# A change to a kernel

A Trainium2 kernel in Tile for eight cores. Each change is traced through the code before it is run; then its result is given, and at the end why.

## The inputs

From the reference program:

~~~python
kernel_name = 'mk_flamingo_gated_d1_seqx_r4_15021d'
~~~

The reference program's inputs, by name, type and shape, before any split over the cores:

~~~text
x: bfloat16 [4, 512, 512]
ctx_2048: bfloat16 [4, 512, 512]
g_xattn: bfloat16 [1]
g_ffn: bfloat16 [1]
L0_ffn_gamma: bfloat16 [512]
L0_ffn_beta: bfloat16 [512]
L0_ffn_mu: bfloat16 [512, 16, 128]
L0_ffn_scale: bfloat16 [1]
L0_ffn_W1: bfloat16 [16, 512, 128]
L0_ffn_b1: bfloat16 [16, 128]
L0_ffn_W2: bfloat16 [16, 128, 512]
L0_ffn_b2: bfloat16 [16, 512]
~~~

## The kernel

This version passes the check below.

~~~python
import concourse.tile as tile
from concourse import mybir
from concourse.libnrt import (
    PhysicalAddress,
    get_dma_mask_from_physical,
    logical_to_physical_core_id,
)
from concourse.masks import make_identity
BF = mybir.dt.bfloat16
F32 = mybir.dt.float32
ALU = mybir.AluOpType
ACT = mybir.ActivationFunctionType
AX = mybir.AxisListType
ENG = mybir.EngineType
MESH = ("core_a", "core_b")
EPS = 1e-5
EXP_SAFE = 30.0
MAGIC_FLOOR = 24576.0
def input_shard_spec():
    return {
        "x": (MESH, "hbm", None),
        "ctx_2048": (MESH, "hbm", None),
        "L0_ffn_mu": (None, ("hbm",) + MESH, None),
        "L0_ffn_W1": ("hbm", None, None),
        "L0_ffn_b1": ("hbm", None),
        "L0_ffn_W2": ("hbm", None, None),
        "L0_ffn_b2": ("hbm", None),
    }
def route(arm, rank):
    chip = arm.logical - arm.logical % 8
    phys = logical_to_physical_core_id(chip + rank, arm.node_id_4)
    pa = PhysicalAddress.from_phys(phys)
    mask = get_dma_mask_from_physical(arm.pa.phys, phys)
    return dict(pid=pa.pnc, routing_id=pa.rid, dma_engine_mask=mask)
def fallback(tc, k):
    nc = tc.nc
    V, S, G, T = nc.vector, nc.scalar, nc.gpsimd, nc.tensor
    pp, ptp = k["pp"], k["ptp"]
    EA, EB, XW, W2, b2b, mu, ident = (k[n] for n in ("EA", "EB", "XW", "W2", "b2b", "mu", "ident"))
    hT, so, b1, x1 = (k[n] for n in ("hT", "so", "b1", "x1"))
    o = k["out"][:].rearrange("b n d -> (b n d)").rearrange("(r p t d) -> p r t d", r=8, p=128, t=2)
    with tc.sbuf_pool(name="fb", bufs=1) as fp:
        idf = fp.tile([128, 128], F32, name="idf")
        V.tensor_copy(idf[:], ident[:])
        L = fp.tile([128, 4, 1024], F32, name="L")
        nmx = fp.tile([128, 4], F32, name="nmx")
        sm = fp.tile([128, 4], F32, name="fsm")
        rns = [k["rn"][:, 0:1], k["rn"][:, 1:2], k["rnp"][:, 0:1], k["rnp"][:, 1:2]]
        for nt in range(4):
            for g in range(2):
                pl = pp.tile([128, 512], F32, name="fpl", tag="ps")
                for c in range(4):
                    T.matmul(pl[:], k["lhs"](nt, c), mu[:, 2 * g : 2 * g + 2, c], start=c == 0, stop=c == 3)
                V.tensor_scalar(L[:, nt, g * 512 : (g + 1) * 512], pl[:], rns[nt], None, ALU.mult)
            V.tensor_reduce(nmx[:, nt : nt + 1], L[:, nt], AX.X, ALU.max, negate=True)
            S.activation(EA[:, nt], L[:, nt], ACT.Exp, bias=nmx[:, nt : nt + 1], accum_out=sm[:, nt : nt + 1])
        for s in range(8):
            pt = ptp.tile([128, 512], BF, name="fpt", tag="pt")
            for nt in range(4):
                T.transpose(pt[:, nt * 128 : (nt + 1) * 128], EA[:, nt, s * 128 : (s + 1) * 128], ident[:])
            V.tensor_copy(EB[:, s], pt[:])
        for s in range(8):
            pl = pp.tile([128, 512], F32, name="fpl2", tag="ps")
            for nt in range(4):
                T.transpose(pl[:, nt * 128 : (nt + 1) * 128], L[:, nt, s * 128 : (s + 1) * 128], idf[:])
            cm = fp.tile([128, 1], F32, name=f"cm{s}")
            V.tensor_reduce(cm[:], pl[:], AX.X, ALU.max, negate=True)
            es = fp.tile([128, 512], BF, name=f"es{s}")
            S.activation(es[:], pl[:], ACT.Exp, bias=cm[:])
            pt = ptp.tile([128, 512], BF, name="fpt2", tag="pt")
            for nt in range(4):
                T.transpose(pt[:, nt * 128 : (nt + 1) * 128], es[:, nt * 128 : (nt + 1) * 128], ident[:])
            V.tensor_copy(EA[:, :, s * 128 : (s + 1) * 128], pt[:].rearrange("p (a b) -> p a b", b=128))
        for e in range(8):
            ph = pp.tile([128, 130], F32, name="fph", tag="ps")
            for nt in range(4):
                T.matmul(ph[:, 0:129], EA[:, nt, e * 128 : (e + 1) * 128], XW[:, nt, e, 0:129], start=nt == 0, stop=nt == 3)
            rc = fp.tile([128, 1], F32, name=f"rc{e}")
            V.reciprocal(rc[:], ph[:, 128:129])
            hs = fp.tile([128, 128], BF, name=f"fhs{e}")
            V.tensor_scalar(hs[:], ph[:, 0:128], rc[:], None, ALU.mult)
            pt = ptp.tile([128, 128], BF, name="fpt3", tag="pt")
            T.transpose(pt[:], hs[:], ident[:])
            S.activation(hT[:, e], pt[:], ACT.Gelu, bias=b1[:, e : e + 1])
            po = pp.tile([128, 512], F32, name="fpo", tag="ps")
            T.matmul(po[:], hT[:, e], W2[:, e], start=True, stop=True)
            V.tensor_tensor(so[:, e], po[:], b2b[:, e], ALU.add)
        pay = fp.tile([128, 2, 1028], F32, name="pay")
        for t in range(2):
            V.tensor_copy(pay[:, t, 0:512], x1[:, t])
            for q in range(2):
                nt = 2 * q + t
                pc = pp.tile([128, 512], F32, name="fpc", tag="ps")
                for s in range(8):
                    T.matmul(pc[:], EB[:, s, nt * 128 : (nt + 1) * 128], so[:, s], start=s == 0, stop=s == 7)
                V.tensor_copy(pay[:, t, 512 + 256 * q : 768 + 256 * q].bitcast(BF), pc[:])
                V.tensor_copy(pay[:, t, 1024 + 2 * q : 1025 + 2 * q], nmx[:, nt : nt + 1])
                V.tensor_copy(pay[:, t, 1025 + 2 * q : 1026 + 2 * q], sm[:, nt : nt + 1])
        allp = fp.tile([128, 8, 1028], F32, name="allp")
        w = fp.tile([128, 6], F32, name="w")
        for t in range(2):
            with tc.collective(replica_groups=[list(range(8))], shared_outs=[allp[:]], sems=1) as cc:
                n = cc.remote_dma_broadcast_einops(allp[:], pay[:, t], remote_sem=cc.sems[0], repeat="R p f -> S p R f")
                cc.wait_inc(cc.sems[0], n, acquire=[allp[:]])
            for r in range(8):
                sides = [(r, 0), (r ^ 1, 1)]
                st = [allp[:, a, 1024 + 2 * q : 1026 + 2 * q] for a, q in sides]
                V.tensor_tensor(w[:, 0:1], st[0][:, 0:1], st[1][:, 0:1], ALU.min)
                for i in range(2):
                    S.activation(w[:, 1 + i : 2 + i], st[i][:, 0:1], ACT.Exp, scale=-1.0, bias=w[:, 0:1])
                V.tensor_scalar(w[:, 3:4], st[0][:, 1:2], w[:, 1:2], None, ALU.mult)
                V.scalar_tensor_tensor(w[:, 4:5], st[1][:, 1:2], w[:, 2:3], w[:, 3:4], ALU.mult, ALU.add)
                V.reciprocal(w[:, 5:6], w[:, 4:5])
                V.tensor_scalar(w[:, 5:6], w[:, 5:6], k["th"][:, 1:2], None, ALU.mult)
                V.tensor_scalar(w[:, 1:3], w[:, 1:3], w[:, 5:6], None, ALU.mult)
                y = fp.tile([128, 512], BF, name=f"fy{r % 4}", tag=f"fy{r % 4}")
                x_ = allp[:, r, 0:512]
                for i, (a, q) in enumerate(sides):
                    u = allp[:, a, 512 + 256 * q : 768 + 256 * q].bitcast(BF)
                    V.scalar_tensor_tensor(x_ if i == 0 else y[:], u, w[:, 1 + i : 2 + i], x_, ALU.mult, ALU.add)
                G.dma_start(out=o[:, r, t], in_=y[:])
def kernel(tc: tile.TileContext, ins: dict, outs: list) -> None:
    nc = tc.nc
    x_d, ctx_d = ins["x"], ins["ctx_2048"]
    mu_d = ins["L0_ffn_mu"]
    out = outs[0]
    order = tc.manual_schedule(engines={ENG.PE, ENG.Activation, ENG.DVE, ENG.Pool})
    V, S, G, T = nc.vector, nc.scalar, nc.gpsimd, nc.tensor
    with (
        tc.sbuf_pool(name="const", bufs=1) as cp,
        tc.psum_pool(name="ps", bufs=5) as pp,
        tc.psum_pool(name="pt", bufs=3) as ptp,
    ):
        flag = cp.tile([1, 1], mybir.dt.int32, name="flag")
        x1 = cp.tile([128, 2, 512], F32, name="x1")
        rn = cp.tile([128, 2], F32, name="rn")
        b1 = cp.tile([128, 8], F32, name="b1")
        th = cp.tile([128, 2], F32, name="th")
        EA = cp.tile([128, 4, 1024], BF, name="EA")
        EB = cp.tile([128, 8, 512], BF, name="EB")
        hT = cp.tile([128, 8, 128], BF, name="hT")
        so = cp.tile([128, 8, 512], BF, name="so")
        with tc.sbuf_pool(name="wk", bufs=1) as wp, order:
            wTs = cp.tile([128, 4, 256], BF, name="wTs")
            wT = cp.tile([128, 2, 4, 256], BF, name="wT")
            e1s = cp.tile([128, 514], F32, name="e1s")
            e1r = cp.tile([128, 514], F32, name="e1r")
            snd = [cp.tile([128, 130], F32, name=f"snd{t}") for t in range(4)]
            rcv = [cp.tile([128, 130], F32, name=f"rcv{t}") for t in range(4)]
            yout = [cp.tile([128, 256], BF, name=f"yout{i}") for i in range(4)]
            gat = [cp.tile([128, 8, 256], BF, name=f"gat{i}") for i in range(4)]
            warm = wp.tile([128, 4], F32, name="warm")
            V.memset(warm[:], 0.0)
            ctx_sb = wp.tile([128, 2, 512], BF, name="ctx_sb")
            x_sb = cp.tile([128, 2, 512], BF, name="x_sb")
            cv = ctx_d[0].rearrange("(nb p) k -> p nb k", p=128)
            nc.sync.dma_start(out=ctx_sb[:, 0], in_=cv[:, 0])
            nc.scalar.dma_start(out=ctx_sb[:, 1], in_=cv[:, 1])
            nc.sync.dma_start(out=x_sb[:], in_=x_d[0].rearrange("(p t) d -> p t d", t=2))
            S.activation(warm[:, 0:1], warm[:, 1:2], ACT.Tanh)
            sc3 = cp.tile([128, 3], BF, name="sc3")
            for i, k in enumerate(("g_xattn", "g_ffn", "L0_ffn_scale")):
                G.dma_start(out=sc3[:, i : i + 1], in_=ins[k][:].partition_broadcast(128))
            mq = cp.tile([128, 4, 256], BF, name="mq")
            mu = cp.tile([128, 4, 4, 256], BF, name="mu")
            nc.sync.dma_start(out=mq[:], in_=mu_d[:].rearrange("(p c) e s -> p c (e s)", p=128))
            gam = cp.tile([128, 512], BF, name="gam")
            bet = cp.tile([128, 512], BF, name="bet")
            nc.sync.dma_start(out=gam[:], in_=ins["L0_ffn_gamma"][:].partition_broadcast(128))
            nc.sync.dma_start(out=bet[:], in_=ins["L0_ffn_beta"][:].partition_broadcast(128))
            b1r = wp.tile([8, 128], BF, name="b1r")
            nc.sync.dma_start(out=b1r[:], in_=ins["L0_ffn_b1"][:])
            W1 = cp.tile([128, 8, 4, 128], BF, name="W1")
            for g in range(2):
                eg = slice(4 * g, 4 * g + 4)
                nc.sync.dma_start(out=W1[:, eg], in_=ins["L0_ffn_W1"][eg].rearrange("e (p c) h -> p e c h", p=128))
            W2 = cp.tile([128, 8, 512], BF, name="W2")
            b2b = cp.tile([128, 8, 512], BF, name="b2b")
            ident = cp.tile([128, 128], BF, name="ident")
            make_identity(nc, ident[:])
            nhalf = cp.tile([128, 8], F32, name="nhalf")
            G.memset(nhalf[:], -0.5)
            ones = cp.tile([128, 128], BF, name="ones")
            G.memset(ones[:], 1.0)
            XW = cp.tile([128, 4, 8, 132], BF, name="XW")
            G.memset(XW[:, :, :, 128:129], 1.0)
            def rsqrt(o, i):
                G.tensor_tensor(o, i, nhalf[:, 0 : i.shape[-1]], ALU.pow)
            with tc.collective(
                replica_groups=[list(range(8))],
                shared_outs=[wT[:], mu[:], e1r[:]] + [t_[:] for t_ in rcv + gat],
                sems=12,
            ) as cc:
                amw = wp.tile([128, 8], BF, name="amw")
                for nb in range(2):
                    V.tensor_reduce(amw[:, 4 * nb : 4 * nb + 4], ctx_sb[:, nb].rearrange("p (b k) -> p b k", k=128), AX.X, ALU.max, apply_absolute_value=True)
                pa = ptp.tile([8, 128], BF, name="pa", tag="pt")
                T.transpose(pa[:], amw[:], ident[:])
                sm = wp.tile([128, 2], F32, name="sm")
                nm = wp.tile([128, 2], F32, name="nm")
                vs = wp.tile([128, 2], F32, name="vs")
                rs = wp.tile([128, 2], F32, name="rs")
                scr = wp.tile([128, 512], BF, name="scr")
                xc = wp.tile([128, 2, 512], F32, name="xc")
                xcb = xc[:].rearrange("p a (b k) -> p (a b) k", k=128)
                am = wp.tile([128, 8], F32, name="am")
                saf = wp.tile([128, 8], F32, name="saf")
                scx = wp.tile([128, 8], F32, name="scx")
                dqx = wp.tile([128, 8], F32, name="dqx")
                qx = wp.tile([128, 8, 128], F32, name="qx")
                px = wp.tile([128, 8, 128], F32, name="px")
                wx = wp.tile([128, 8, 128], F32, name="wx")
                rx = wp.tile([128, 8, 128], BF, name="rx")
                dgx = wp.tile([128, 8, 128], BF, name="dgx")
                xT = wp.tile([128, 4, 256], BF, name="xT")
                def x_sum(t):
                    S.activation(scr[:], x_sb[:, t], ACT.Copy, accum_out=sm[:, t : t + 1])
                def x_mean(t):
                    V.tensor_scalar(nm[:, t : t + 1], sm[:, t : t + 1], -1.0 / 512, None, ALU.mult)
                def x_center(t):
                    S.activation(xc[:, t], x_sb[:, t], ACT.Identity, bias=nm[:, t : t + 1])
                def x_var(t):
                    S.activation(scr[:], x_sb[:, t], ACT.Square, bias=nm[:, t : t + 1], accum_out=vs[:, t : t + 1])
                def x_rstd(t):
                    V.tensor_scalar(rs[:, t : t + 1], vs[:, t : t + 1], 1.0 / 512, EPS, ALU.mult, ALU.add)
                    rsqrt(rs[:, t : t + 1], rs[:, t : t + 1])
                def x_max(t):
                    sl = slice(t * 4, t * 4 + 4)
                    V.tensor_reduce(am[:, sl], xcb[:, sl], AX.X, ALU.max, apply_absolute_value=True)
                def x_scale(t):
                    sl = slice(t * 4, t * 4 + 4)
                    V.tensor_scalar(saf[:, sl], am[:, sl], rs[:, t : t + 1], 1e-4, ALU.mult, ALU.max)
                    V.reciprocal(scx[:, sl], saf[:, sl])
                    V.tensor_scalar(scx[:, sl], scx[:, sl], rs[:, t : t + 1], 448.0, ALU.mult, ALU.mult)
                    V.tensor_scalar(dqx[:, sl], saf[:, sl], 1.0 / 448.0, None, ALU.mult)
                def x_q(t):
                    sl = slice(t * 4, t * 4 + 4)
                    V.tensor_tensor(qx[:, sl], xcb[:, sl], scx[:, sl].unsqueeze(2).to_broadcast([128, 4, 128]), ALU.mult)
                def x_p(t):
                    sl = slice(t * 4, t * 4 + 4)
                    S.activation(px[:, sl], qx[:, sl], ACT.Abs, scale=1048576.0)
                def x_round_a(t):
                    sl = slice(t * 4, t * 4 + 4)
                    V.scalar_tensor_tensor(wx[:, sl], px[:, sl], MAGIC_FLOOR, qx[:, sl], ALU.max, ALU.add)
                def x_round_b(t):
                    sl = slice(t * 4, t * 4 + 4)
                    V.scalar_tensor_tensor(rx[:, sl], px[:, sl], MAGIC_FLOOR, wx[:, sl], ALU.max, ALU.subtract)
                def x_diag(t, lo=0, hi=4):
                    for i in range(t * 4 + lo, t * 4 + hi):
                        G.tensor_scalar(dgx[:, i], ident[:], dqx[:, i : i + 1], None, ALU.mult)
                def x_flip(t):
                    pt = pp.tile([128, 4, 128], F32, name="ptx", tag="ps")
                    for kb in range(4):
                        T.matmul(pt[:, kb], rx[:, t * 4 + kb], dgx[:, t * 4 + kb], start=True, stop=True)
                    S.activation(xT[:, :, t * 128 : (t + 1) * 128], pt[:], ACT.Copy)
                x_sum(0)
                musq = wp.tile([128, 4, 256], BF, name="musq")
                def mu_sq(*cs):
                    for c in cs:
                        G.tensor_tensor(musq[:, c], mq[:, c], mq[:, c], ALU.mult)
                mu_sq(0, 1)
                amc = wp.tile([8, 1], BF, name="amc")
                V.tensor_reduce(amc[:], pa[:], AX.X, ALU.max)
                pb = pp.tile([128, 8], F32, name="pb", tag="ps")
                T.matmul(pb[:], amc[:].to_broadcast([8, 128]), ident[0:8, 0:8], start=True, stop=True)
                x_mean(0)
                x_center(0)
                safw = wp.tile([128, 8], F32, name="safw")
                V.tensor_scalar(safw[:], pb[:], 1e-6, None, ALU.max)
                scw = wp.tile([128, 8], F32, name="scw")
                V.reciprocal(scw[:], safw[:])
                V.tensor_scalar(scw[:], scw[:], 448.0, None, ALU.mult)
                qw = wp.tile([128, 2, 512], F32, name="qw")
                pw = wp.tile([128, 2, 512], F32, name="pw")
                ww = wp.tile([128, 2, 512], F32, name="ww")
                rw = wp.tile([128, 2, 512], BF, name="rw")
                for kb in range(4):
                    sl = slice(kb * 128, (kb + 1) * 128)
                    V.tensor_scalar(qw[:, 0, sl], ctx_sb[:, 0, sl], scw[:, kb : kb + 1], None, ALU.mult)
                for kb in range(4):
                    sl = slice(kb * 128, (kb + 1) * 128)
                    S.activation(qw[:, 1, sl], ctx_sb[:, 1, sl], ACT.Copy, scale=scw[:, 4 + kb : 5 + kb])
                    if kb == 1:
                        S.activation(pw[:, 0], qw[:, 0], ACT.Abs, scale=1048576.0)
                S.activation(pw[:, 1], qw[:, 1], ACT.Abs, scale=1048576.0)
                S.activation(th[:], sc3[:, 0:2], ACT.Tanh)
                x_var(0)
                mu_sq(2, 3)
                x_max(0)
                dqw = wp.tile([128, 8], F32, name="dqw")
                pn = pp.tile([128, 2], F32, name="pn", tag="ps")
                rmu = wp.tile([128, 2], F32, name="rmu")
                ptw0 = ptp.tile([128, 4, 128], BF, name="ptw0", tag="pt")
                ptw1 = [pp.tile([128, 2, 128], BF, name=f"ptw1{h}", tag="ps") for h in range(2)]
                ptw = [[ptw0[:, kb] for kb in range(4)], [ptw1[kb // 2][:, kb % 2] for kb in range(4)]]
                wTv = wTs[:].rearrange("p a (b k) -> p a b k", k=128)
                def w_flip(nb):
                    for kb in range(4):
                        T.transpose(ptw[nb][kb], rw[:, nb, kb * 128 : (kb + 1) * 128], ident[:])
                def w_out(nb, lo, hi):
                    for kb in range(lo, hi):
                        S.activation(wTv[:, kb, nb], ptw[nb][kb], ACT.Copy, scale=dqw[:, 4 * nb + kb : 4 * nb + kb + 1])
                def keep_warm(n):
                    pw_ = pp.tile([128, 512], F32, name="pw_", tag="ps")
                    for i in range(n):
                        T.matmul(pw_[:], ident[:], x_sb[:, 0], start=i == 0, stop=i == n - 1)
                V.scalar_tensor_tensor(ww[:, 0], pw[:, 0], MAGIC_FLOOR, qw[:, 0], ALU.max, ALU.add)
                V.scalar_tensor_tensor(rw[:, 0], pw[:, 0], MAGIC_FLOOR, ww[:, 0], ALU.max, ALU.subtract)
                for s in range(2):
                    for c in range(4):
                        T.matmul(pn[:, s : s + 1], musq[:, c, s * 128 : (s + 1) * 128], ones[:, 0:1], start=c == 0, stop=c == 3)
                w_flip(0)
                V.tensor_scalar(rmu[:], pn[:], 1e-24, None, ALU.max)
                rsqrt(rmu[:], rmu[:])
                V.tensor_scalar(dqw[:], safw[:], th[:, 0:1], 1.0 / 448.0, ALU.mult, ALU.mult)
                V.scalar_tensor_tensor(ww[:, 1], pw[:, 1], MAGIC_FLOOR, qw[:, 1], ALU.max, ALU.add)
                w_out(0, 0, 4)
                x_rstd(0)
                V.scalar_tensor_tensor(rw[:, 1], pw[:, 1], MAGIC_FLOOR, ww[:, 1], ALU.max, ALU.subtract)
                w_flip(1)
                keep_warm(7)
                x_scale(0)
                x_diag(0, 0, 1)
                V.tensor_tensor(wTv[:, 0:2, 1], ptw1[0][:], dqw[:, 4:6].unsqueeze(2).to_broadcast([128, 2, 128]), ALU.mult)
                w_out(1, 2, 4)
                x_sum(1)
                for arm in tc.SwitchCoreId([ENG.Pool], n=128):
                    r = arm.logical % 8
                    for to in (r ^ 1, r):
                        cc.remote_dma(wT[:, r % 2], wTs[:], remote_sem=cc.sems[1], **route(arm, to))
                x_q(0)
                x_p(0)
                x_diag(0, 1, 4)
                x_mean(1)
                x_center(1)
                x_var(1)
                rhl = wp.tile([128, 2, 2], BF, name="rhl")
                V.tensor_copy(rhl[:, 0], rmu[:])
                V.tensor_tensor(rhl[:, 1], rmu[:], rhl[:, 0], ALU.subtract)
                x_round_a(0)
                x_round_b(0)
                x_rstd(1)
                rmb = wp.tile([128, 256], F32, name="rmb")
                pr = pp.tile([128, 2, 128], F32, name="pr", tag="ps")
                for j in range(2):
                    for k in range(2):
                        T.matmul(pr[:, j], rhl[:, k, j : j + 1].to_broadcast([128, 128]), ident[:], start=k == 0, stop=k == 1)
                S.activation(rmb[:], pr[:].rearrange("p a b -> p (a b)"), ACT.Copy)
                x_flip(0)
                keep_warm(2)
                for c in range(4):
                    G.tensor_tensor(mq[:, c], mq[:, c], rmb[:], ALU.mult)
                x_max(1)
                for arm in tc.SwitchCoreId([ENG.Pool], n=128):
                    r = arm.logical % 8
                    for to in (r ^ 4, r ^ 6, r ^ 2, r):
                        cc.remote_dma(mu[:, r // 2], mq[:], remote_sem=cc.sems[10], **route(arm, to))
                x_scale(1)
                x_q(1)
                x_p(1)
                x_diag(1, 0, 2)
                cc.wait_inc(cc.sems[1], 32, acquire=[wT[:]])
                st2 = wp.tile([128, 2, 6], F32, name="st2")
                mv2 = wp.tile([128, 2, 2], F32, name="mv2")
                r2 = wp.tile([128, 2], F32, name="r2")
                ssq = wp.tile([128, 2], F32, name="ssq")
                junk = wp.tile([128, 512], BF, name="junk")
                xg = wp.tile([128, 2, 512], F32, name="xg")
                xl = cp.tile([128, 2, 512], BF, name="xl")
                e1v = e1s[:, 0:512].bitcast(BF).rearrange("p (c n) -> p c n", c=4)
                pms = {}
                def attend(t):
                    pm = pp.tile([128, 512], F32, name="pm", tag="ps")
                    pms[t] = pm
                    T.matmul(pm[:], ident[:], x_sb[:, t], start=True, stop=False)
                    for kb in range(4):
                        T.matmul(pm[:], xT[:, kb, t * 128 : (t + 1) * 128], wT[:, :, kb], start=False, stop=kb == 3)
                def ln_a(t):
                    pm = pms[t]
                    V.bn_stats(st2[:, t], pm[:])
                    V.bn_aggr(mv2[:, t], st2[:, t])
                    V.tensor_scalar(r2[:, t : t + 1], mv2[:, t, 1:2], 1.0 + EPS, EPS * EPS, ALU.mult, ALU.add)
                    rsqrt(r2[:, t : t + 1], r2[:, t : t + 1])
                    V.scalar_tensor_tensor(xg[:, t], pm[:], mv2[:, t, 0:1], gam[:], ALU.subtract, ALU.mult)
                    S.activation(x1[:, t], pm[:], ACT.Copy)
                def ln_b(t):
                    V.scalar_tensor_tensor(xl[:, t], xg[:, t], r2[:, t : t + 1], bet[:], ALU.mult, ALU.add)
                    if t == 0:
                        x_round_a(1)
                        x_round_b(1)
                    pt = ptp.tile([128, 4, 128], BF, name="ptn", tag="pt")
                    for c in range(4):
                        T.transpose(pt[:, c], xl[:, t, c::4], ident[:])
                    if t == 0:
                        S.activation(e1v[:, :, 0:128], pt[:], ACT.Copy)
                    else:
                        V.tensor_copy(e1v[:, :, 128:256], pt[:])
                    S.activation(junk[:], xl[:, t], ACT.Square, accum_out=ssq[:, t : t + 1])
                def ln_c(t):
                    V.tensor_scalar(rn[:, t : t + 1], ssq[:, t : t + 1], 1e-24, None, ALU.max)
                    rsqrt(rn[:, t : t + 1], rn[:, t : t + 1])
                    V.tensor_scalar(rn[:, t : t + 1], rn[:, t : t + 1], sc3[:, 2:3], None, ALU.mult)
                attend(0)
                keep_warm(13)
                late = wT[:, 0, 0, 0:1]
                V.tensor_copy(W2[:, 0, 0:1], late)
                V.tensor_copy(b2b[:, 0, 0:1], late)
                nc.sync.dma_start(out=W2[:], in_=ins["L0_ffn_W2"][:].rearrange("e p d -> p e d"))
                nc.sync.dma_start(out=b2b[:], in_=ins["L0_ffn_b2"][:].partition_broadcast(128))
                ln_a(0)
                x_diag(1, 2, 4)
                ln_b(0)
                pb1 = ptp.tile([128, 8], BF, name="pb1", tag="pt")
                T.transpose(pb1[:], b1r[:], ident[0:8, 0:8])
                rsum2 = wp.tile([128, 4, 2], F32, name="rsum2")
                rsum = cp.tile([128, 4], F32, name="rsum")
                e1w = e1r[:, 0:512].bitcast(BF).rearrange("p (c n) -> p c n", c=4)
                rnp = e1r[:, 512:514]
                def lhs(nt, c):
                    return (e1v, e1w)[nt // 2][:, c, (nt % 2) * 128 : (nt % 2 + 1) * 128]
                def proj(nt, gs=(0, 1)):
                    for g in gs:
                        px_ = pp.tile([128, 4, 128], F32, name="pxw", tag="ps")
                        for c in range(4):
                            T.matmul(px_[:], lhs(nt, c), W1[:, g * 4 : g * 4 + 4, c], start=c == 0, stop=c == 3)
                        o_ = XW[:, nt, g * 4 : g * 4 + 4, 0:128]
                        if g == 1 or nt < 2:
                            S.activation(o_, px_[:], ACT.Copy)
                        else:
                            V.tensor_copy(o_, px_[:])
                def logits(nt, midway=None):
                    sc = rn[:, nt : nt + 1] if nt < 2 else rnp[:, nt - 2 : nt - 1]
                    for g in range(2):
                        pl = pp.tile([128, 512], F32, name="pl", tag="ps")
                        for c in range(4):
                            T.matmul(pl[:], lhs(nt, c), mu[:, 2 * g : 2 * g + 2, c], start=c == 0, stop=c == 3)
                            if g == 1 and c == 1 and midway:
                                midway()
                        S.activation(EA[:, nt, g * 512 : (g + 1) * 512], pl[:], ACT.Exp, scale=sc, accum_out=rsum2[:, nt, g : g + 1])
                def flip(s):
                    pt = ptp.tile([128, 512], BF, name="ptE", tag="pt")
                    for nt in range(4):
                        T.transpose(pt[:, nt * 128 : (nt + 1) * 128], EA[:, nt, s * 128 : (s + 1) * 128], ident[:])
                    if s in (2, 3, 4, 5):
                        S.activation(EB[:, s], pt[:], ACT.Copy)
                    else:
                        V.tensor_copy(EB[:, s], pt[:])
                x_flip(1)
                proj(0, (0,))
                attend(1)
                ln_c(0)
                proj(0, (1,))
                ln_a(1)
                cc.wait_inc(cc.sems[10], 48, acquire=[mu[:]])
                logits(0, lambda: ln_b(1))
                ln_c(1)
                V.tensor_copy(e1s[:, 512:514], rn[:])
                for arm in tc.SwitchCoreId([ENG.Pool], n=128):
                    r = arm.logical % 8
                    cc.remote_dma(e1r[:], e1s[:], remote_sem=cc.sems[0], **route(arm, r ^ 1))
                V.tensor_copy(b1[:], pb1[:])
                sq = wp.tile([1, 1], F32, name="sq")
                V.tensor_tensor(sq[:], sc3[0:1, 2:3], sc3[0:1, 2:3], ALU.mult)
                V.tensor_scalar(flag[:], sq[:], EXP_SAFE * EXP_SAFE, None, ALU.is_gt)
                proj(1)
                logits(1)
                cc.wait_inc(cc.sems[0], 16, acquire=[e1r[:]])
                logits(2)
                logits(3)
                S.activation(warm[:, 2:3], warm[:, 1:2], ACT.Gelu)
                V.tensor_tensor(rsum[:], rsum2[:, :, 0], rsum2[:, :, 1], ALU.add)
                V.tensor_copy(snd[0][:, 128:130], rsum[:, 2:4])
                hs = wp.tile([128, 8, 128], BF, name="hs")
                rcs = wp.tile([128, 8], F32, name="rcs")
                def hid_a(k):
                    ph = pp.tile([128, 2, 130], F32, name="ph", tag="ps")
                    for j in range(2):
                        e = 2 * k + j
                        for nt in range(4):
                            T.matmul(ph[:, j, 0:129], EA[:, nt, e * 128 : (e + 1) * 128], XW[:, nt, e, 0:129], start=nt == 0, stop=nt == 3)
                    V.reciprocal(rcs[:, 2 * k : 2 * k + 2], ph[:, :, 128])
                    for j in range(2):
                        e = 2 * k + j
                        V.tensor_scalar(hs[:, e], ph[:, j, 0:128], rcs[:, e : e + 1], None, ALU.mult)
                def hid_b(k):
                    pt = ptp.tile([128, 2, 128], BF, name="pth", tag="pt")
                    for j in range(2):
                        e = 2 * k + j
                        T.transpose(pt[:, j], hs[:, e], ident[:])
                    for j in range(2):
                        e = 2 * k + j
                        S.activation(hT[:, e], pt[:, j], ACT.Gelu, bias=b1[:, e : e + 1])
                def slot_out(e):
                    po = pp.tile([128, 512], F32, name="po", tag="ps")
                    T.matmul(po[:], hT[:, e], W2[:, e], start=True, stop=True)
                    if e in (1, 3, 5):
                        S.activation(so[:, e], po[:], ACT.Copy)
                        G.tensor_tensor(so[:, e], so[:, e], b2b[:, e], ALU.add)
                    else:
                        V.tensor_tensor(so[:, e], po[:], b2b[:, e], ALU.add)
                proj(2, (0,))
                proj(3, (0,))
                flip(0)
                flip(1)
                hid_a(0)
                hid_a(1)
                proj(2, (1,))
                hid_b(0)
                proj(3, (1,))
                hid_b(1)
                flip(2)
                flip(3)
                slot_out(1)
                hid_a(2)
                slot_out(0)
                hid_a(3)
                flip(4)
                flip(5)
                slot_out(3)
                hid_b(2)
                slot_out(2)
                flip(6)
                hid_b(3)
                flip(7)
                slot_out(5)
                slot_out(4)
                slot_out(6)
                slot_out(7)
                def combine(nt, lo=0, hi=512):
                    pc = pp.tile([128, hi - lo], F32, name="pc", tag="ps")
                    for s in range(8):
                        T.matmul(pc[:], EB[:, s, nt * 128 : (nt + 1) * 128], so[:, s, lo:hi], start=s == 0, stop=s == 7)
                    return pc
                den = wp.tile([128, 2], F32, name="den")
                z = wp.tile([128, 2, 512], F32, name="z")
                o = out[:].rearrange("b n d -> (b n d)").rearrange("(r p t d) -> p r t d", r=8, p=128, t=2)
                def send(dst, srcs, sem, local, arm, to):
                    way = route(arm, to)
                    cc.remote_dma(dst, srcs, remote_sem=cc.sems[sem], local_sem=cc.sems[local], **way)
                    return bin(way["dma_engine_mask"]).count("1")
                def give(i):
                    pc = combine(2 + i // 2, (i % 2) * 256, (i % 2) * 256 + 256)
                    S.activation(snd[i][:, 0:128].bitcast(BF), pc[:], ACT.Copy)
                    n = 130 if i == 0 else 128
                    for arm in tc.SwitchCoreId([ENG.Pool], n=128):
                        r = arm.logical % 8
                        cc.remote_dma(rcv[i][:, 0:n], snd[i][:, 0:n], remote_sem=cc.sems[2 + i], **route(arm, r ^ 1))
                def take(i):
                    t, sl = i // 2, slice((i % 2) * 256, (i % 2) * 256 + 256)
                    cc.wait_inc(cc.sems[2 + i], 16, acquire=[rcv[i][:]])
                    if i == 0:
                        V.tensor_tensor(den[:], rsum[:, 0:2], rcv[0][:, 128:130], ALU.add)
                        V.reciprocal(den[:], den[:])
                        V.tensor_scalar(den[:], den[:], th[:, 1:2], None, ALU.mult)
                    V.scalar_tensor_tensor(z[:, t, sl], rcv[i][:, 0:128].bitcast(BF), den[:, t : t + 1], x1[:, t, sl], ALU.mult, ALU.add)
                def finish(i):
                    t, sl = i // 2, slice((i % 2) * 256, (i % 2) * 256 + 256)
                    pc = combine(t, sl.start, sl.stop)
                    V.scalar_tensor_tensor(yout[i][:], pc[:], den[:, t : t + 1], z[:, t, sl], ALU.mult, ALU.add)
                def ship(*js):
                    for arm in tc.SwitchCoreId([ENG.Pool], n=128):
                        r = arm.logical % 8
                        if r:
                            for i in js:
                                send(gat[i][:, r], yout[i][:], 6 + i, 11, arm, 0)
                give(0)
                give(1)
                give(2)
                take(0)
                finish(0)
                take(1)
                finish(1)
                ship(0, 1)
                give(3)
                take(2)
                finish(2)
                take(3)
                finish(3)
                for arm in tc.SwitchCoreId([ENG.Pool, ENG.SP], n=128):
                    r = arm.logical % 8
                    for i in range(4):
                        part = o[:, :, i // 2, (i % 2) * 256 : (i % 2) * 256 + 256]
                        if r == 0:
                            nc.sync.dma_start(out=part[:, 0], in_=yout[i][:])
                            cc.wait_inc(cc.sems[6 + i], 3 * 16 + 4 * 8, acquire=[gat[i][:]])
                            nc.sync.dma_start(out=part[:, 1:8], in_=gat[i][:, 1:8])
                        elif i >= 2:
                            n = send(gat[i][:, r], yout[i][:], 6 + i, 11, arm, 0)
                    if r:
                        cc.wait_inc(cc.sems[11], 4 * n, acquire_for_writing=[y_[:] for y_ in yout])
        big = nc.values_load(flag[0:1, 0:1], engines=[ENG.PE, ENG.Activation, ENG.DVE, ENG.Pool], min_val=0, max_val=1)
        with tc.If(big > 0):
            fallback(tc, locals())
~~~

## The check

Each version is built for the chip and then run in the instruction-level simulator with its race detector on. The run must end, and the outputs must be finite and agree with the reference within bounds. A version can fail by a data race, a semaphore race, a deadlock, NaN or inf, wrong values, a read of memory that it has not written, or a refusal by the build. The simulator fills memory that was never written with NaN and refuses most reads of bytes that still belong to an earlier tile. Tile gives a tile its slot at its first write; tiles of one tag take their slots in the order in which the code first writes them, while other ready work may be reordered; a deadlock over slots is found when the kernel is built. The race detector takes semaphore waits and drains, with what follows from them, as order. Queue order serves between TensorE's matmuls and transposes, except in the row-tile case below; on another engine it does not order a compute instruction's write after an earlier compute instruction's read, whatever the distance. It also counts as data races, when nothing orders them, two engines on one PSUM bank and 32-partition quadrant, reads included; two matmuls from different row tiles of one tiling mode into one bank and quadrant; and two Pool instructions in which different Q7 cores both read or both write the same 16 partitions, the cores being counted from each operand's start partition. A wait on an engine's compute instruction covers its earlier compute instructions. Most reads of SBUF or PSUM bytes last written under another tensor's name are refused, padding included.

## Change 1, to the kernel above

~~~diff
--- before.py
+++ after.py
@@ -254,6 +254,7 @@
                         T.matmul(pt[:, kb], rx[:, t * 4 + kb], dgx[:, t * 4 + kb], start=True, stop=True)
                     S.activation(xT[:, :, t * 128 : (t + 1) * 128], pt[:], ACT.Copy)
                 x_sum(0)
+                x_sum(1)
                 musq = wp.tile([128, 4, 256], BF, name="musq")
                 def mu_sq(*cs):
                     for c in cs:
@@ -264,6 +265,7 @@
                 pb = pp.tile([128, 8], F32, name="pb", tag="ps")
                 T.matmul(pb[:], amc[:].to_broadcast([8, 128]), ident[0:8, 0:8], start=True, stop=True)
                 x_mean(0)
+                x_mean(1)
                 x_center(0)
                 safw = wp.tile([128, 8], F32, name="safw")
                 V.tensor_scalar(safw[:], pb[:], 1e-6, None, ALU.max)
@@ -318,12 +320,12 @@
                 x_rstd(0)
                 V.scalar_tensor_tensor(rw[:, 1], pw[:, 1], MAGIC_FLOOR, ww[:, 1], ALU.max, ALU.subtract)
                 w_flip(1)
-                keep_warm(7)
+                keep_warm(4)
                 x_scale(0)
                 x_diag(0, 0, 1)
                 V.tensor_tensor(wTv[:, 0:2, 1], ptw1[0][:], dqw[:, 4:6].unsqueeze(2).to_broadcast([128, 2, 128]), ALU.mult)
                 w_out(1, 2, 4)
-                x_sum(1)
+                x_center(1)
                 for arm in tc.SwitchCoreId([ENG.Pool], n=128):
                     r = arm.logical % 8
                     for to in (r ^ 1, r):
@@ -331,23 +333,22 @@
                 x_q(0)
                 x_p(0)
                 x_diag(0, 1, 4)
-                x_mean(1)
-                x_center(1)
-                x_var(1)
                 rhl = wp.tile([128, 2, 2], BF, name="rhl")
                 V.tensor_copy(rhl[:, 0], rmu[:])
                 V.tensor_tensor(rhl[:, 1], rmu[:], rhl[:, 0], ALU.subtract)
-                x_round_a(0)
-                x_round_b(0)
-                x_rstd(1)
                 rmb = wp.tile([128, 256], F32, name="rmb")
                 pr = pp.tile([128, 2, 128], F32, name="pr", tag="ps")
                 for j in range(2):
                     for k in range(2):
                         T.matmul(pr[:, j], rhl[:, k, j : j + 1].to_broadcast([128, 128]), ident[:], start=k == 0, stop=k == 1)
                 S.activation(rmb[:], pr[:].rearrange("p a b -> p (a b)"), ACT.Copy)
+                x_var(1)
+                x_round_a(0)
+                x_rstd(1)
+                x_round_b(0)
+                keep_warm(2)
                 x_flip(0)
-                keep_warm(2)
+                keep_warm(1)
                 for c in range(4):
                     G.tensor_tensor(mq[:, c], mq[:, c], rmb[:], ALU.mult)
                 x_max(1)
@@ -386,7 +387,6 @@
                 def ln_b(t):
                     V.scalar_tensor_tensor(xl[:, t], xg[:, t], r2[:, t : t + 1], bet[:], ALU.mult, ALU.add)
                     if t == 0:
-                        x_round_a(1)
                         x_round_b(1)
                     pt = ptp.tile([128, 4, 128], BF, name="ptn", tag="pt")
                     for c in range(4):
@@ -395,8 +395,8 @@
                         S.activation(e1v[:, :, 0:128], pt[:], ACT.Copy)
                     else:
                         V.tensor_copy(e1v[:, :, 128:256], pt[:])
+                def ln_c(t):
                     S.activation(junk[:], xl[:, t], ACT.Square, accum_out=ssq[:, t : t + 1])
-                def ln_c(t):
                     V.tensor_scalar(rn[:, t : t + 1], ssq[:, t : t + 1], 1e-24, None, ALU.max)
                     rsqrt(rn[:, t : t + 1], rn[:, t : t + 1])
                     V.tensor_scalar(rn[:, t : t + 1], rn[:, t : t + 1], sc3[:, 2:3], None, ALU.mult)
@@ -407,6 +407,7 @@
                 V.tensor_copy(b2b[:, 0, 0:1], late)
                 nc.sync.dma_start(out=W2[:], in_=ins["L0_ffn_W2"][:].rearrange("e p d -> p e d"))
                 nc.sync.dma_start(out=b2b[:], in_=ins["L0_ffn_b2"][:].partition_broadcast(128))
+                x_round_a(1)
                 ln_a(0)
                 x_diag(1, 2, 4)
                 ln_b(0)
~~~

### Trace

1. Hunks in order.
 - `x_sum(1)` moves up behind `x_sum(0)`: ACT, `scr`, `sm[:, 1]`.
 - `x_mean(1)` moves up behind `x_mean(0)`: DVE, `nm[:, 1]`.
 - `keep_warm(7)` becomes `keep_warm(4)`: PE, tag `ps`. `x_center(1)` takes the old place of `x_sum(1)`: ACT, `xc[:, 1]`.
 - `x_var(1)`, `x_round_a(0)`, `x_rstd(1)`, `x_round_b(0)` go behind the `rmb` copy; `keep_warm(2)` goes ahead of `x_flip(0)` and `keep_warm(1)` follows it, one more `ps` tile.
 - `x_round_a(1)` leaves `ln_b(0)` and runs before `ln_a(0)`: DVE, `wx[:, 4:8]`.
 - The `Square` into `junk`/`ssq` moves from `ln_b` to the head of `ln_c`.
 No semaphore, shape or pool size changes.

2. Is each moved statistic written before it is read? `x_sum(1)` reads `x_sb[:, 1]`, filled by the one DMA that also fills half 0. `x_mean(1)` reads `sm[:, 1:2]` after it. `x_center(1)` and `x_var(1)` read `nm[:, 1:2]` after that. `x_rstd(1)` reads `vs[:, 1:2]` and follows `x_var(1)`. `x_max(1)` reads `xcb[:, 4:8]`, written by `x_center(1)`. `x_scale(1)` needs `am` and `rs`, both earlier. The producer always precedes, under the same name.

3. Does `scr` race now that two sums are adjacent? Both are ACT writes of the whole tile, and nobody reads it; the live results go to separate columns of `sm`. The ScalarE queue is strict FIFO per the Trainium skill, and Tile tracks write-after-write on the tile and supplies any needed wait. `xc[:, 1]` is disjoint from `xcb[:, 0:4]`, which `x_max(0)` and `x_q(0)` read. Closed.

4. Can the reshuffled middle form a cycle under the fixed order? DVE runs `rhl` copy, `rhl` subtract, `x_round_a(0)`, the `vs` scaling, `x_round_b(0)`. ACT runs `x_p(0)`, the `rmb` copy, `x_var(1)`, then the copy of `x_flip(0)`. PE runs `pr`, `keep_warm(2)`, `x_flip(0)`, `keep_warm(1)`. The `rmb` copy waits for PE `pr`, which waits for `rhl`, already ahead on DVE. The scaling waits for `x_var(1)`, which needs only `nm`. PE `x_flip(0)` waits for `rx` from `x_round_b(0)`. Pool has `x_diag(0, 1, 4)`, then the power of `x_rstd(1)`, then the `mq` products needing `rmb`. Every wait points backwards in program order.

5. Does the extra `ps` tile jam five slots? First writes run: pb 1, pn 2, ptw1[0] 3, ptw1[1] 4, `pw_` 5, pr 6, `pw_` 7, ptx 8, `pw_` 9, pm(0) 10, `pw_` 11, ptx(1) 12, pxw 13, pm(1) 14, pxw 15. Taking each from the tile five earlier: 6 needs pb, read by `safw`; 7 needs pn, read by `rmu`; 8 needs ptw1[0], read by the DVE product; 9 needs ptw1[1], read by `w_out(1, 2, 4)`; 11 needs pr, read by the `rmb` copy; 13 needs ptx(0), read by its ACT copy; 15 needs pm(0), whose last read is in `ln_a(0)`. All these releases stand earlier in the code. With n = 1, `keep_warm` has start and stop both true, and its tile is never read.

6. Does rounding half 1 split safely? `x_round_a(1)` reads `px[:, 4:8]` and `qx[:, 4:8]`, written by `x_q(1)` and `x_p(1)` before `attend(0)`. `x_round_b(1)` still follows in `ln_b(0)`, and `x_flip(1)` after that reads `rx`. Between them nothing rewrites `px`, `qx` or `wx`. The operands are those of the old form.

7. Does the late `Square` starve `ln_c` or lock it? `ln_c(t)` now writes `ssq` immediately before DVE reads it. For t = 0: ACT does the `e1v` copy, the `x_flip(1)` copy, the `proj(0, (0,))` copy, then Square(0). Those need PE work that depends on `x_round_b(1)`, ahead of the DVE max. `attend(1)` needs `xT` from the `x_flip(1)` copy, ahead of Square(0). For t = 1: `ln_b(1)` runs midway in `logits(0)`, whose transposes need DVE `xl` and the power of `ln_a(1)` on Pool; Pool's earlier power for `rn[:, 0]` needs Square(0), already passed. Exp g = 1 finishes, then Square(1) reads `xl[:, 1]`, which nothing rewrites.

8. Does the exchange still send complete data? `ln_c(1)` still precedes `V.tensor_copy(e1s[:, 512:514], rn[:])`, then the remote DMA to `r ^ 1`. `logits(0)` reads `rn[:, 0:1]` after `ln_c(0)`, and `logits(1)` reads column 1 after `ln_c(1)`. Semaphore counts 32, 48 and 16 stay.

9. No fault found; the arithmetic is the same, only reordered. The riskiest new access is the DVE read of `ssq` behind the relocated Square, closed by that Square being the first line of `ln_c` with its ACT predecessors free of it. The forecast is a pass.

Verdict before the run: it passes the check (chance of passing: 94 in 100).

### Result

The version passed the check.

## Why change 1 passed

A near version read memory that it had not written, or went out of bounds:

~~~text
concourse.bass_interp.WorkerFailure: Worker process crashed during simulation: 1 (exit code 1), 2 (exit code 1), 3 (exit code 1), 4 (exit code 1), 5 (exit code 1), 6 (exit code 1), 7 (exit code 1), 8 (exit code 1)
Worker 1 raised RuntimeError: Attempt to read data for sbuf tensor vs_184 (id: 54) accessed memory that's uninitialized
(The other workers' errors are in this exception's `raised`, and on stderr.)
~~~

From that version to this one:

~~~diff
--- before.py
+++ after.py
@@ -337,7 +337,4 @@
                 V.tensor_copy(rhl[:, 0], rmu[:])
                 V.tensor_tensor(rhl[:, 1], rmu[:], rhl[:, 0], ALU.subtract)
-                x_round_a(0)
-                x_rstd(1)
-                x_round_b(0)
                 rmb = wp.tile([128, 256], F32, name="rmb")
                 pr = pp.tile([128, 2, 128], F32, name="pr", tag="ps")
@@ -347,4 +344,7 @@
                 S.activation(rmb[:], pr[:].rearrange("p a b -> p (a b)"), ACT.Copy)
                 x_var(1)
+                x_round_a(0)
+                x_rstd(1)
+                x_round_b(0)
                 keep_warm(2)
                 x_flip(0)
~~~

The place most exposed was the sum of squared deviations of half 1, `vs[:, 1:2]`. Its only writer is `x_var(1)`, through `accum_out=vs[:, t : t + 1]`. `x_rstd(1)` reads that column in `V.tensor_scalar(rs[:, t : t + 1], vs[:, t : t + 1], ...)`.

Tile builds dependencies from the order in which the code is traced. A read traced ahead of the write gets no wait for it and finds unwritten bytes. This version prints `x_var(1)`, `x_round_a(0)`, `x_rstd(1)`, `x_round_b(0)`, so ACT's write comes first and DVE waits for it.

The near version had `x_rstd(1)` before the `rmb` and `pr` lines and `x_var(1)` after them. At that read only `x_var(0)` had filled column 0. Its message names tensor `vs_184` as uninitialized, which is this tile; that the reader was `x_rstd(1)` follows from the two hunks, since `x_rstd(0)` already had its column.

The rule comes from the check (unwritten memory may as a rule not be read) and from the code. Moving the three calls back below `x_var(1)` is the whole difference between the two versions.

On a chip. No chip run of this version is shown, and a pass in the simulator leaves that open.

The trace in hindsight. The trace's step 2 decided it: "`x_rstd(1)` reads `vs[:, 1:2]` and follows `x_var(1)`".

Step 4 is false in "`x_var(1)`, which needs only `nm`": it also reads `x_sb[:, 1]`, loaded long before, so its conclusion stands. Step 7 is false for the `e1v` copy in "Those need PE work that depends on `x_round_b(1)`": that copy's transposes read only `xl` and `ident` and stand ahead of `x_flip(1)` on PE, so it waits for less and the conclusion stands. Step 9 is false in "the arithmetic is the same, only reordered": the dummy matmuls of `keep_warm` before `x_max(1)` fall from 7 + 2 = 9 to 4 + 2 + 1 = 7, none of them read. The slot list in step 5 recounts correctly, 1 to 15.

Step 9 names `ssq` as riskiest, while the near run broke on `vs`. The pass settles the slot and cycle doubts of steps 4, 5 and 7 for the build and simulator. No step rested on left-out lines.

To carry over. When helper calls that share a small statistics tile are moved past each other, check for each column that its writing call still precedes its reading call in the traced code; a write to the other column does not count.
